# A change to a kernel

A Trainium2 kernel in Tile for eight cores. Each change is traced through the code before it is run; then its result is given, and at the end why.

## The kernel

This version passes the check below.

~~~python
import concourse.bass as bass
import concourse.tile as tile
from concourse import mybir
from concourse.masks import make_identity
from concourse.kernels.custom_comms.mesh import tile_mesh_allgather_device
F32 = mybir.dt.float32
BF = mybir.dt.bfloat16
ALU = mybir.AluOpType
ACTF = mybir.ActivationFunctionType
AX = mybir.AxisListType
NT = 4
def input_shard_spec():
    sh = ("core_a", "core_b", "hbm")
    return {"x": (sh, None, None), "ctx_512": (sh, None, None)}
def kernel(tc, ins, outs):
    nc = tc.nc
    x, ctx = ins["x"], ins["ctx_512"]
    Wqkv, bqkv = ins["L0_attn_Wqkv_w"], ins["L0_attn_Wqkv_b"]
    Wo, bo = ins["L0_attn_out_w"], ins["L0_attn_out_b"]
    gw = ins["L0_ffn_gate_w"]
    bgu, bdn = ins["L0_ffn_base_gate_up"], ins["L0_ffn_base_down"]
    egu, edn = ins["L0_ffn_expert_gate_up"], ins["L0_ffn_expert_down"]
    out = outs[0]
    NB = 2
    with (
        tc.sbuf_pool(name="const", bufs=1) as cp,
        tc.sbuf_pool(name="wt", bufs=1) as wp,
        tc.sbuf_pool(name="work", bufs=2) as sp,
        tc.sbuf_pool(name="pp", bufs=8) as ppool,
        tc.psum_pool(name="psb", bufs=6) as psb,
        tc.psum_pool(name="psy", bufs=2) as psy,
    ):
        def bank(shape, dt):
            return psb.tile(shape, dt, name="b")
        xb = cp.tile([128, NB, 256], BF, name="xb")
        nc.sync.dma_start(out=xb[:], in_=x.rearrange("b p d -> p b d"))
        wq_s = cp.tile([128, 2, 256], BF, name="wq_s")
        nc.scalar.dma_start(out=wq_s[:], in_=Wqkv[0:256, :].rearrange("(c p) d -> p c d", p=128))
        wkv_s = cp.tile([32, 256], BF, name="wkv_s")
        nc.sync.dma_start(out=wkv_s[:], in_=Wqkv[256:288, :])
        ident = cp.tile([128, 128], BF, name="ident")
        make_identity(nc, ident[:])
        brow = cp.tile([128, 288], BF, name="brow")
        borow = cp.tile([128, 256], BF, name="borow")
        nc.vector.memset(brow[:], 0.0)
        nc.vector.memset(borow[:], 0.0)
        nc.scalar.dma_start(out=brow[0:1, :], in_=bqkv.rearrange("(o e) -> o e", o=1))
        cb_s = cp.tile([128, NB, 64], BF, name="cb_s")
        nc.sync.dma_start(out=cb_s[:], in_=ctx.rearrange("b p d -> p b d"))
        wo_s = cp.tile([128, 2, 256], BF, name="wo_s")
        nc.sync.dma_start(out=wo_s[:], in_=Wo.rearrange("(c p) d -> p c d", p=128))
        gw_s = cp.tile([128, 2, 8], BF, name="gw_s")
        nc.sync.dma_start(out=gw_s[:], in_=gw.rearrange("(c p) e -> p c e", p=128))
        nc.sync.dma_start(out=borow[0:1, :], in_=bo.rearrange("(o e) -> o e", o=1))
        gus, dns = [], []
        for e in range(9):
            g = wp.tile([128, 2, 1024], BF, name=f"gu{e}")
            d = wp.tile([128, 4, 256], BF, name=f"dn{e}")
            gs = bgu if e == 0 else egu[e - 1]
            ds = bdn if e == 0 else edn[e - 1]
            nc.sync.dma_start(out=g[:], in_=gs.rearrange("(c p) n -> p c n", p=128))
            nc.sync.dma_start(out=d[:], in_=ds.rearrange("(c p) n -> p c n", p=128))
            gus.append(g)
            dns.append(d)
        onesr = cp.tile([128, 256], BF, name="onesr")
        nc.vector.memset(onesr[:], 0.0)
        nc.vector.memset(onesr[0:1, :], 1.0)
        mhalf = cp.tile([128, 1], F32, name="mhalf")
        nc.vector.memset(mhalf[:], -0.5)
        mpads = []
        for i in range(4):
            mp_ = cp.tile([128, 128], BF, name=f"mpad{i}")
            nc.vector.memset(mp_[:], 0.0)
            mpads.append(mp_)
        vA = cp.tile([128, NB, 17], BF, name="vA")
        nc.vector.memset(vA[:], 1.0)
        WkP = cp.tile([128, 2, 2, 128], BF, name="WkP")
        nc.vector.memset(WkP[:], 0.0)
        bkP = cp.tile([128, 2, 128], BF, name="bkP")
        nc.vector.memset(bkP[:], 0.0)
        vX = []
        for b in range(NB):
            v_ = cp.tile([128, 8, 9], BF, name=f"vX{b}")
            nc.vector.memset(v_[:], 1.0)
            vX.append(v_)
        NEG = -1.0e30
        mk = cp.tile([128, 2, 128], BF, name="mk")
        nc.gpsimd.memset(mk[:], 0.0)
        nc.gpsimd.affine_select(out=mk[:, 0, :], in_=mk[:, 0, :], pattern=[[-1, 128]],
                                compare_op=ALU.is_ge, fill=NEG, base=0, channel_multiplier=1)
        nc.gpsimd.affine_select(out=mk[:, 1, :], in_=mk[:, 1, :], pattern=[[1, 128]],
                                compare_op=ALU.is_ge, fill=NEG, base=0, channel_multiplier=-1)
        cpads = []
        for b in range(NB):
            cpad = cp.tile([128, 2, 4, 128], BF, name=f"cpad{b}")
            nc.gpsimd.memset(cpad[:], 0.0)
            cpads.append(cpad)
        identf = cp.tile([128, 128], F32, name="identf")
        nc.gpsimd.tensor_copy(out=identf[:], in_=ident[:])
        xT = cp.tile([128, 2, 256], BF, name="xT")
        ps = bank([128, 2, 256], BF)
        for b in range(NB):
            for dc in range(2):
                nc.tensor.transpose(ps[:, dc, b * 128:(b + 1) * 128], xb[:, b, dc * 128:(dc + 1) * 128], ident[:])
        nc.scalar.copy(out=xT[:], in_=ps[:])
        WT = cp.tile([128, 2, 288], BF, name="WT")
        ps = bank([128, 2, 288], BF)
        for dc in range(2):
            nc.tensor.transpose(ps[:, dc, 256:288], wkv_s[:, dc * 128:(dc + 1) * 128], ident[0:32, 0:32])
            for c in range(2):
                nc.tensor.transpose(ps[:, dc, c * 128:(c + 1) * 128], wq_s[:, c, dc * 128:(dc + 1) * 128], ident[:])
        nc.vector.tensor_copy(out=WT[:], in_=ps[:])
        for gi in range(2):
            nc.vector.tensor_copy(
                out=WkP[:, :, gi, :].rearrange("p c (j r) -> p c j r", j=4)[:, :, :, gi * 16:gi * 16 + 16],
                in_=WT[:, :, 256:272].unsqueeze(2).to_broadcast([128, 2, 4, 16]))
            nc.gpsimd.tensor_copy(
                out=bkP[:, gi, :].rearrange("p (j r) -> p j r", j=4)[:, :, gi * 16:gi * 16 + 16],
                in_=brow[:, 256:272].unsqueeze(1).to_broadcast([128, 4, 16]))
        qTs, kPs = [], []
        for b in range(NB):
            tb = slice(b * 128, (b + 1) * 128)
            qT = cp.tile([128, 2, 128], BF, name=f"qT{b}")
            ps = bank([128, 2, 128], F32)
            for c in range(2):
                for dc in range(2):
                    nc.tensor.matmul(ps[:, c, :], lhsT=WT[:, dc, c * 128:(c + 1) * 128], rhs=xT[:, dc, tb], start=(dc == 0), stop=False)
                nc.tensor.matmul(ps[:, c, :], lhsT=brow[:, c * 128:(c + 1) * 128], rhs=onesr[:, tb], start=False, stop=True)
            nc.scalar.copy(out=qT[:], in_=ps[:])
            kP = cp.tile([128, 2, 128], BF, name=f"kP{b}")
            ps = bank([128, 2, 128], F32)
            for gi in range(2):
                for dc in range(2):
                    nc.tensor.matmul(ps[:, gi, :], lhsT=WkP[:, dc, gi, :], rhs=xT[:, dc, tb], start=(dc == 0), stop=False)
                nc.tensor.matmul(ps[:, gi, :], lhsT=bkP[:, gi, :], rhs=onesr[:, tb], start=False, stop=True)
            nc.vector.tensor_copy(out=kP[:], in_=ps[:])
            qTs.append(qT)
            kPs.append(kP)
        sel1 = cp.tile([128, 4], F32, name="sel1")
        nc.vector.tensor_reduce(out=sel1[:], in_=ident[:].rearrange("p (j r) -> p r j", j=4)[:, 0:4, :],
                                axis=AX.X, op=ALU.add)
        sel = cp.tile([128, 4, 128], BF, name="sel")
        nc.gpsimd.tensor_copy(out=sel[:], in_=sel1[:].unsqueeze(2).to_broadcast([128, 4, 128]))
        ps = bank([128, NB, 16], F32)
        for b in range(NB):
            for dc in range(2):
                nc.tensor.matmul(ps[:, b, :], lhsT=xT[:, dc, b * 128:(b + 1) * 128], rhs=WT[:, dc, 272:288], start=(dc == 0), stop=False)
            nc.tensor.matmul(ps[:, b, :], lhsT=onesr[:, 0:128], rhs=brow[:, 272:288], start=False, stop=True)
        nc.scalar.copy(out=vA[:, :, 0:16], in_=ps[:])
        nblk = [0]
        def attn_block(qf, kf, scale, masked):
            mpad = mpads[nblk[0] % 4]
            nblk[0] += 1
            Ss = []
            for hf in range(2):
                tl = [bank([128, 4, 128], F32) for _ in range(2)]
                if masked:
                    for jj in range(2):
                        nc.tensor.matmul(tl[jj][:], lhsT=ident[:],
                                         rhs=mk[:, 0, :].unsqueeze(1).to_broadcast([128, 4, 128]),
                                         start=True, stop=False, skip_group_check=True)
                for u in range(4):
                    for jj in range(2):
                        j = hf * 2 + jj
                        nc.tensor.matmul(tl[jj][:, u, :], lhsT=qf(j, u), rhs=kf(j, u), start=not masked, stop=True,
                                         skip_group_check=True)
                for jj in range(2):
                    j = hf * 2 + jj
                    nc.vector.tensor_reduce(out=mpad[:, 32 * j:32 * j + 4], in_=tl[jj][:], axis=AX.X, op=ALU.max, negate=True)
            P = []
            for hf in range(2):
                mps = bank([128, 128], BF)
                hs = slice(64 * hf, 64 * hf + 64)
                nc.tensor.transpose(mps[hs, :], mpad[:, hs], ident[:])
                mT = sp.tile([128, 128], BF, name=f"mT{hf}")
                nc.vector.tensor_copy(out=mT[hs, :], in_=mps[hs, :])
                tl = [bank([128, 4, 128], F32) for _ in range(2)]
                if masked:
                    for jj in range(2):
                        nc.tensor.matmul(tl[jj][:], lhsT=ident[:],
                                         rhs=mk[:, 1, :].unsqueeze(1).to_broadcast([128, 4, 128]),
                                         start=True, stop=False, skip_group_check=True)
                for u in range(4):
                    for jj in range(2):
                        j = hf * 2 + jj
                        nc.tensor.matmul(tl[jj][:, u, :], lhsT=kf(j, u), rhs=qf(j, u), start=(not masked and u == 0), stop=False,
                                         skip_group_check=True)
                for u in range(4):
                    for jj in range(2):
                        j = hf * 2 + jj
                        nc.tensor.matmul(tl[jj][:, u, :], lhsT=sel[32 * j:32 * j + 32, u, :],
                                         rhs=mT[32 * j:32 * j + 32, :], start=False, stop=True,
                                         skip_group_check=True)
                for jj in range(2):
                    pt = ppool.tile([128, 4, 128], BF, name="P")
                    nc.scalar.activation(out=pt[:], in_=tl[jj][:], func=ACTF.Exp, scale=scale)
                    P.append(pt)
            return P
        def ln_stats(xp):
            st = sp.tile([128, 6], F32, name="st")
            nc.vector.bn_stats(out=st[:], in_=xp)
            mv = sp.tile([128, 2], F32, name="mv")
            nc.vector.bn_aggr(out=mv[:], in_=st[:])
            ve = sp.tile([128, 1], F32, name="ve")
            nc.vector.tensor_scalar_add(out=ve[:], in0=mv[:, 1:2], scalar1=1e-5)
            rs = sp.tile([128, 1], F32, name="rs")
            nc.gpsimd.tensor_tensor(out=rs[:], in0=ve[:], in1=mhalf[:], op=ALU.pow)
            return mv, rs
        def normalize(eng, o, xp, mv, rs):
            eng.tensor_scalar(out=o, in0=xp, scalar1=mv[:, 0:1], scalar2=rs[:], op0=ALU.subtract, op1=ALU.mult)
        gwf = cp.tile([128, 2, 8], F32, name="gwf")
        gcs = cp.tile([128, 8], F32, name="gcs")
        onesf = cp.tile([128, 128], F32, name="onesf")
        WoT = cp.tile([128, 2, 256], BF, name="WoT")
        x2Ts = [cp.tile([128, 2, 128], BF, name=f"x2T{b}") for b in range(NB)]
        xss = [cp.tile([128, 8, 2, 128], BF, name=f"xs{b}") for b in range(NB)]
        x2h = [cp.tile([128, 256], BF, name=f"x2h{b}") for b in range(NB)]
        x2l = [cp.tile([128, 256], BF, name=f"x2l{b}") for b in range(NB)]
        kX = [cp.tile([128, 2, 4, 128], BF, name=f"kX{b}") for b in range(NB)]
        def self_attn(b):
            qT, kP = qTs[b], kPs[b]
            P = attn_block(
                lambda j, u: qT[32 * j:32 * j + 32, u // 2, :],
                lambda j, u: kP[32 * j:32 * j + 32, u % 2, :], 0.25, True)
            pv = psy.tile([128, 16, 17], F32, name="y")
            for j in range(4):
                for u in range(4):
                    h = 8 * (u // 2) + 2 * j + u % 2
                    nc.tensor.matmul(pv[:, h, :], lhsT=P[j][:, u, :], rhs=vA[:, b, :], start=True, stop=True)
            rec = sp.tile([128, 16], F32, name="rec")
            nc.vector.reciprocal(out=rec[:], in_=pv[:, :, 16])
            cx = sp.tile([128, 16, 16], BF, name="cx")
            nc.vector.tensor_tensor(out=cx[:], in0=pv[:, :, 0:16], in1=rec[:].unsqueeze(2).to_broadcast([128, 16, 16]), op=ALU.mult)
            ps = bank([128, 2, 128], BF)
            cxf = cx[:].rearrange("p h d -> p (h d)")
            for dc in range(2):
                nc.tensor.transpose(ps[:, dc, :], cxf[:, dc * 128:(dc + 1) * 128], ident[:])
            cT = sp.tile([128, 2, 128], BF, name="cT")
            nc.vector.tensor_copy(out=cT[:], in_=ps[:])
            ao = psy.tile([128, 256], F32, name="y")
            nc.tensor.matmul(ao[:], lhsT=onesr[:, 0:128], rhs=borow[:], start=True, stop=False)
            nc.tensor.matmul(ao[:], lhsT=ident[:], rhs=xb[:, b, :], start=False, stop=False)
            for dc in range(2):
                nc.tensor.matmul(ao[:], lhsT=cT[:, dc, :], rhs=WoT[:, dc, :], start=False, stop=(dc == 1))
            mv, rs = ln_stats(ao[:])
            x1b = sp.tile([128, 256], BF, name="x1b")
            normalize(nc.vector, x1b[:], ao[:], mv, rs)
            ps = bank([128, 2, 128], BF)
            for dc in range(2):
                nc.tensor.transpose(ps[:, dc, :], x1b[:, dc * 128:(dc + 1) * 128], ident[:])
            x1T = sp.tile([128, 2, 128], BF, name="x1T")
            nc.vector.tensor_copy(out=x1T[:], in_=ps[:])
            nmr = sp.tile([128, 1], F32, name="nmr")
            nc.vector.tensor_scalar(out=nmr[:], in0=mv[:, 0:1], scalar1=rs[:], scalar2=-1.0, op0=ALU.mult, op1=ALU.mult)
            x1 = sp.tile([128, 256], F32, name="x1")
            nc.scalar.activation(out=x1[:], in_=ao[:], func=ACTF.Identity, bias=nmr[:], scale=rs[:])
            return x1T, x1
        def cross_attn(b, x1T, x1):
            pv = psy.tile([128, 32, 9], F32, name="y")
            for c in range(2):
                P = attn_block(
                    lambda j, u: x1T[32 * j:32 * j + 32, c, :],
                    lambda j, u: kX[b][32 * j:32 * j + 32, c, u, :], 8.0 ** -0.5, False)
                for j in range(4):
                    for u in range(4):
                        g = 4 * c + j
                        nc.tensor.matmul(pv[:, 4 * g + u, :], lhsT=P[j][:, u, :], rhs=vX[b][:, g, :], start=True, stop=True)
            rec = sp.tile([128, 32], F32, name="rec2")
            nc.vector.reciprocal(out=rec[:], in_=pv[:, :, 8])
            xo = sp.tile([128, 32, 8], F32, name="xo")
            nc.vector.tensor_tensor(out=xo[:], in0=pv[:, :, 0:8], in1=rec[:].unsqueeze(2).to_broadcast([128, 32, 8]), op=ALU.mult)
            xp = sp.tile([128, 256], F32, name="xp")
            nc.vector.tensor_tensor(out=xp[:], in0=xo[:].rearrange("p h d -> p (h d)"), in1=x1[:], op=ALU.add)
            ps = bank([128, 2, 128], F32)
            for dc in range(2):
                nc.tensor.transpose(ps[:, dc, :], xp[:, dc * 128:(dc + 1) * 128], identf[:])
            xpT = sp.tile([128, 2, 128], F32, name="xpT")
            nc.scalar.copy(out=xpT[:], in_=ps[:])
            lp = bank([128, 8], F32)
            for dc in range(2):
                nc.tensor.matmul(lp[:], lhsT=xpT[:, dc, :], rhs=gwf[:, dc, :], start=(dc == 0), stop=(dc == 1))
            mv, rs = ln_stats(xp[:])
            normalize(nc.vector, x2h[b][:], xp[:], mv, rs)
            ps = bank([128, 2, 128], BF)
            for dc in range(2):
                nc.tensor.transpose(ps[:, dc, :], x2h[b][:, dc * 128:(dc + 1) * 128], ident[:])
            nc.scalar.copy(out=x2Ts[b][:], in_=ps[:])
            nmean = sp.tile([128, 1], F32, name="nmean")
            nc.vector.tensor_scalar_mul(out=nmean[:], in0=mv[:, 0:1], scalar1=-1.0)
            lg = sp.tile([128, 8], F32, name="lg")
            nc.vector.scalar_tensor_tensor(out=lg[:], in0=gcs[:], scalar=nmean[:], in1=lp[:], op0=ALU.mult, op1=ALU.add)
            m8 = sp.tile([128, 8], F32, name="m8")
            nc.vector.max(out=m8[:], in_=lg[:])
            dl = sp.tile([128, 8], F32, name="dl")
            nc.vector.tensor_scalar(out=dl[:], in0=lg[:], scalar1=m8[:, 0:1], scalar2=rs[:], op0=ALU.subtract, op1=ALU.mult)
            ex = sp.tile([128, 8], F32, name="ex")
            nc.scalar.activation(out=ex[:], in_=dl[:], func=ACTF.Exp)
            ws = sp.tile([128, 8], F32, name="ws")
            wsum = sp.tile([128, 1], F32, name="wsum")
            nc.vector.scalar_tensor_tensor(out=ws[:], in0=lg[:], scalar=m8[:, 1:2], in1=ex[:], op0=ALU.is_ge, op1=ALU.mult, accum_out=wsum[:])
            wr = sp.tile([128, 1], F32, name="wr")
            nc.vector.reciprocal(out=wr[:], in_=wsum[:])
            cmb = sp.tile([128, 8], BF, name="cmb")
            nc.vector.tensor_scalar_mul(out=cmb[:], in0=ws[:], scalar1=wr[:])
            for hf in range(2):
                ps = bank([128, 4, 128], F32)
                for e in range(4):
                    ee = hf * 4 + e
                    nc.tensor.matmul(ps[:, e, :], lhsT=cmb[:, ee:ee + 1].to_broadcast([128, 128]), rhs=ident[:], start=True, stop=True)
                cbT = sp.tile([128, 4, 128], BF, name="cbT")
                nc.scalar.copy(out=cbT[:], in_=ps[:])
                for e in range(4):
                    ee = hf * 4 + e
                    eng = nc.vector if ee < 3 else nc.gpsimd
                    eng.tensor_tensor(out=xss[b][:, ee, :, :], in0=x2Ts[b][:],
                                      in1=cbT[:, e, :].unsqueeze(1).to_broadcast([128, 2, 128]), op=ALU.mult)
            x2f = sp.tile([128, 256], F32, name="x2f")
            normalize(nc.gpsimd, x2f[:], xp[:], mv, rs)
            nc.gpsimd.tensor_tensor(out=x2l[b][:], in0=x2f[:], in1=x2h[b][:], op=ALU.subtract)
        x1s = {}
        for b in range(NB):
            if b == 0:
                ps = bank([128, 2, 256], BF)
                for dc in range(2):
                    for c in range(2):
                        nc.tensor.transpose(ps[:, dc, c * 128:(c + 1) * 128], wo_s[:, c, dc * 128:(dc + 1) * 128], ident[:])
                nc.scalar.copy(out=WoT[:], in_=ps[:])
            for gi in range(4):
                nc.gpsimd.tensor_copy(
                    out=cpads[b][:, :, gi, :].rearrange("p c (j r) -> p c j r", j=4)[:, :, :, gi * 8:gi * 8 + 8],
                    in_=cb_s[:, b, :].rearrange("p (c j d) -> p c j d", c=2, j=4))
            nc.gpsimd.tensor_copy(out=vX[b][:, :, 0:8], in_=cb_s[:, b, :].rearrange("p (g d) -> p g d", g=8))
            ps = bank([128, 8, 128], BF)
            for i in range(8):
                nc.tensor.transpose(ps[:, i, :], cpads[b][:, i // 4, i % 4, :], ident[:])
            nc.scalar.copy(out=kX[b][:], in_=ps[:].rearrange("p (c g) t -> p c g t", c=2))
        nc.gpsimd.tensor_copy(out=gwf[:], in_=gw_s[:])
        nc.gpsimd.memset(onesf[:], 1.0)
        ps = bank([128, 8], F32)
        for dc in range(2):
            nc.tensor.matmul(ps[:], lhsT=onesf[:], rhs=gwf[:, dc, :], start=(dc == 0), stop=(dc == 1))
        nc.scalar.copy(out=gcs[:], in_=ps[:])
        for b in range(NB):
            x1s[b] = self_attn(b)
        for b in range(NB):
            cross_attn(b, *x1s[b])
        mines = [cp.tile([128, 256], BF, name=f"mine{b}") for b in range(NB)]
        everys = [cp.tile([128, 8, 256], BF, name=f"every{b}") for b in range(NB)]
        for b in range(NB):
            y = psy.tile([128, 256], F32, name="y")
            nc.tensor.matmul(y[:], lhsT=ident[:], rhs=x2h[b][:], start=True, stop=False)
            nc.tensor.matmul(y[:], lhsT=ident[:], rhs=x2l[b][:], start=False, stop=False)
            for e in range(9):
                g = bank([128, 4, 128], F32)
                u = bank([128, 4, 128], F32)
                for ch in range(4):
                    for dc in range(2):
                        nc.tensor.matmul(g[:, ch, :], lhsT=gus[e][:, dc, ch * 128:ch * 128 + 128], rhs=x2Ts[b][:, dc, :], start=(dc == 0), stop=(dc == 1))
                for ch in range(4):
                    co = 512 + ch * 128
                    for dc in range(2):
                        r = x2Ts[b][:, dc, :] if e == 0 else xss[b][:, e - 1, dc, :]
                        nc.tensor.matmul(u[:, ch, :], lhsT=gus[e][:, dc, co:co + 128], rhs=r, start=(dc == 0), stop=(dc == 1))
                sg = sp.tile([128, 4, 128], BF, name="sg")
                h = sp.tile([128, 4, 128], BF, name="h")
                if b == 0 and e < NT:
                    th = sp.tile([128, 4, 128], BF, name="th")
                    nc.scalar.activation(out=th[:], in_=g[:], func=ACTF.Tanh, scale=0.5)
                    gh = sp.tile([128, 4, 128], F32, name="gh")
                    nc.scalar.activation(out=gh[:], in_=g[:], func=ACTF.Copy, scale=0.5)
                    nc.vector.scalar_tensor_tensor(out=sg[:], in0=th[:], scalar=1.0, in1=gh[:], op0=ALU.add, op1=ALU.mult)
                else:
                    nc.scalar.activation(out=sg[:], in_=g[:], func=ACTF.Silu)
                nc.vector.tensor_tensor(out=h[:], in0=u[:], in1=sg[:], op=ALU.mult)
                for ch in range(4):
                    nc.tensor.matmul(y[:], lhsT=h[:, ch, :], rhs=dns[e][:, ch, :], start=False, stop=(e == 8 and ch == 3))
            mv, rs = ln_stats(y[:])
            normalize(nc.vector, mines[b][:], y[:], mv, rs)
            tile_mesh_allgather_device(tc, everys[b][:], mines[b][:], "R p f -> S p R f", replica_groups=[list(range(8))])
            nc.sync.dma_start(out=out.rearrange("(r b) p d -> b p r d", b=NB)[b], in_=everys[b][:])
~~~

## The check

Each version is built for the chip and then run in the instruction-level simulator with its race detector on. The run must end, and the outputs must be finite and agree with the reference within bounds. A version can fail by a data race, a semaphore race, a deadlock, NaN or inf, wrong values, a read of memory that it has not written, or a refusal by the build. The simulator fills memory that was never written with NaN and refuses most reads of bytes that still belong to an earlier tile. Tile gives a tile its slot at its first write; tiles of one tag take their slots in the order in which the code first writes them, while other ready work may be reordered; a deadlock over slots is found when the kernel is built.

## Change 1, to the kernel above

~~~diff
--- before.py
+++ after.py
@@ -4,11 +4,12 @@
 from concourse.masks import make_identity
 from concourse.kernels.custom_comms.mesh import tile_mesh_allgather_device
 F32 = mybir.dt.float32
+I32 = mybir.dt.int32
 BF = mybir.dt.bfloat16
 ALU = mybir.AluOpType
 ACTF = mybir.ActivationFunctionType
 AX = mybir.AxisListType
-NT = 4
+SELF_LIM, CTX_LIM, X1_LIM = 279.0, 324.0, 121.0
 def input_shard_spec():
     sh = ("core_a", "core_b", "hbm")
     return {"x": (sh, None, None), "ctx_512": (sh, None, None)}
@@ -90,6 +91,10 @@
                                 compare_op=ALU.is_ge, fill=NEG, base=0, channel_multiplier=1)
         nc.gpsimd.affine_select(out=mk[:, 1, :], in_=mk[:, 1, :], pattern=[[1, 128]],
                                 compare_op=ALU.is_ge, fill=NEG, base=0, channel_multiplier=-1)
+        mk01 = cp.tile([128, 128], BF, name="mk01")
+        nc.gpsimd.memset(mk01[:], 1.0)
+        nc.gpsimd.affine_select(out=mk01[:], in_=mk01[:], pattern=[[1, 128]],
+                                compare_op=ALU.is_ge, fill=0.0, base=0, channel_multiplier=-1)
         cpads = []
         for b in range(NB):
             cpad = cp.tile([128, 2, 4, 128], BF, name=f"cpad{b}")
@@ -148,7 +153,7 @@
             nc.tensor.matmul(ps[:, b, :], lhsT=onesr[:, 0:128], rhs=brow[:, 272:288], start=False, stop=True)
         nc.scalar.copy(out=vA[:, :, 0:16], in_=ps[:])
         nblk = [0]
-        def attn_block(qf, kf, scale, masked):
+        def attn_block_max(qf, kf, scale, masked):
             mpad = mpads[nblk[0] % 4]
             nblk[0] += 1
             Ss = []
@@ -196,32 +201,89 @@
                     nc.scalar.activation(out=pt[:], in_=tl[jj][:], func=ACTF.Exp, scale=scale)
                     P.append(pt)
             return P
+        def attn_block(qf, kf, scale, masked, safe):
+            if not safe:
+                return attn_block_max(qf, kf, scale, masked)
+            P = []
+            for hf in range(2):
+                tl = [bank([128, 4, 128], F32) for _ in range(2)]
+                for u in range(4):
+                    for jj in range(2):
+                        j = hf * 2 + jj
+                        nc.tensor.matmul(tl[jj][:, u, :], lhsT=kf(j, u), rhs=qf(j, u), start=True, stop=True,
+                                         skip_group_check=True)
+                for jj in range(2):
+                    pt = ppool.tile([128, 4, 128], BF, name="P")
+                    nc.scalar.activation(out=pt[:], in_=tl[jj][:], func=ACTF.Exp, scale=scale)
+                    if masked:
+                        nc.vector.tensor_tensor(out=pt[:], in0=pt[:], in1=mk01[:].unsqueeze(1).to_broadcast([128, 4, 128]), op=ALU.mult)
+                    P.append(pt)
+            return P
         def ln_stats(xp):
             st = sp.tile([128, 6], F32, name="st")
             nc.vector.bn_stats(out=st[:], in_=xp)
             mv = sp.tile([128, 2], F32, name="mv")
             nc.vector.bn_aggr(out=mv[:], in_=st[:])
-            ve = sp.tile([128, 1], F32, name="ve")
-            nc.vector.tensor_scalar_add(out=ve[:], in0=mv[:, 1:2], scalar1=1e-5)
             rs = sp.tile([128, 1], F32, name="rs")
-            nc.gpsimd.tensor_tensor(out=rs[:], in0=ve[:], in1=mhalf[:], op=ALU.pow)
+            nc.gpsimd.tensor_scalar(out=rs[:], in0=mv[:, 1:2], scalar1=1e-5, scalar2=-0.5, op0=ALU.add, op1=ALU.pow)
             return mv, rs
         def normalize(eng, o, xp, mv, rs):
             eng.tensor_scalar(out=o, in0=xp, scalar1=mv[:, 0:1], scalar2=rs[:], op0=ALU.subtract, op1=ALU.mult)
+        F6 = cp.tile([128, 6], F32, name="F6")
+        lim = cp.tile([128, 6], F32, name="lim")
+        nc.gpsimd.memset(lim[:, 0:2], SELF_LIM)
+        nc.gpsimd.memset(lim[:, 2:4], CTX_LIM)
+        nc.gpsimd.memset(lim[:, 4:6], X1_LIM)
+        h16 = cp.tile([128, 8], BF, name="h16")
+        h8 = cp.tile([128, 16], BF, name="h8")
+        nc.vector.tensor_reduce(out=h16[:], in_=ident[:].rearrange("p (h d) -> p h d", d=16), axis=AX.X, op=ALU.max)
+        nc.vector.tensor_reduce(out=h8[:], in_=ident[:].rearrange("p (h d) -> p h d", d=8), axis=AX.X, op=ALU.max)
+        def check_self(b):
+            sq = sp.tile([128, 3, 128], BF, name="sq")
+            nc.gpsimd.tensor_tensor(out=sq[:, 0:2, :], in0=qTs[b][:], in1=qTs[b][:], op=ALU.mult)
+            nc.gpsimd.tensor_tensor(out=sq[:, 2, :], in0=kPs[b][:, 0, :], in1=kPs[b][:, 0, :], op=ALU.mult)
+            ps = bank([128, 17], F32)
+            for c in range(2):
+                nc.tensor.matmul(ps[:, 8 * c:8 * c + 8], lhsT=sq[:, c, :], rhs=h16[:], start=True, stop=True)
+            nc.tensor.matmul(ps[:, 16:17], lhsT=sq[:, 2, :], rhs=h16[:, 0:1], start=True, stop=True)
+            nc.vector.tensor_reduce(out=F6[:, b:b + 1], in_=ps[:], axis=AX.X, op=ALU.max)
+            cq = sp.tile([128, 64], F32, name="cq")
+            nc.gpsimd.tensor_tensor(out=cq[:], in0=cb_s[:, b, :], in1=cb_s[:, b, :], op=ALU.mult)
+            cn = sp.tile([128, 8], F32, name="cn")
+            nc.vector.tensor_reduce(out=cn[:], in_=cq[:].rearrange("p (g d) -> p g d", d=8), axis=AX.X, op=ALU.add)
+            nc.vector.tensor_reduce(out=F6[:, 2 + b:3 + b], in_=cn[:], axis=AX.X, op=ALU.max)
+        def check_cross(b, x1T):
+            sq = sp.tile([128, 3, 128], BF, name="sq")
+            nc.gpsimd.tensor_tensor(out=sq[:, 0:2, :], in0=x1T[:], in1=x1T[:], op=ALU.mult)
+            ps = bank([128, 32], F32)
+            for c in range(2):
+                nc.tensor.matmul(ps[:, 16 * c:16 * c + 16], lhsT=sq[:, c, :], rhs=h8[:], start=True, stop=True)
+            nc.vector.tensor_reduce(out=F6[:, 4 + b:5 + b], in_=ps[:], axis=AX.X, op=ALU.max)
+        def check_all():
+            ok = sp.tile([128, 6], F32, name="ok")
+            nc.vector.tensor_tensor(out=ok[:], in0=F6[:], in1=lim[:], op=ALU.is_le)
+            ps = bank([1, 6], F32)
+            nc.tensor.matmul(ps[:], lhsT=onesf[:, 0:1], rhs=ok[:], start=True, stop=True)
+            cnt = cp.tile([1, 1], I32, name="cnt")
+            cf = sp.tile([1, 1], F32, name="cf")
+            nc.vector.tensor_reduce(out=cf[:], in_=ps[:], axis=AX.X, op=ALU.add)
+            nc.vector.tensor_copy(out=cnt[:], in_=cf[:])
+            return cnt
         gwf = cp.tile([128, 2, 8], F32, name="gwf")
         gcs = cp.tile([128, 8], F32, name="gcs")
         onesf = cp.tile([128, 128], F32, name="onesf")
         WoT = cp.tile([128, 2, 256], BF, name="WoT")
         x2Ts = [cp.tile([128, 2, 128], BF, name=f"x2T{b}") for b in range(NB)]
         xss = [cp.tile([128, 8, 2, 128], BF, name=f"xs{b}") for b in range(NB)]
+        x2Hs = [cp.tile([128, 2, 128], BF, name=f"x2H{b}") for b in range(NB)]
         x2h = [cp.tile([128, 256], BF, name=f"x2h{b}") for b in range(NB)]
         x2l = [cp.tile([128, 256], BF, name=f"x2l{b}") for b in range(NB)]
         kX = [cp.tile([128, 2, 4, 128], BF, name=f"kX{b}") for b in range(NB)]
-        def self_attn(b):
+        def self_attn(b, safe):
             qT, kP = qTs[b], kPs[b]
             P = attn_block(
                 lambda j, u: qT[32 * j:32 * j + 32, u // 2, :],
-                lambda j, u: kP[32 * j:32 * j + 32, u % 2, :], 0.25, True)
+                lambda j, u: kP[32 * j:32 * j + 32, u % 2, :], 0.25, True, safe)
             pv = psy.tile([128, 16, 17], F32, name="y")
             for j in range(4):
                 for u in range(4):
@@ -255,12 +317,12 @@
             x1 = sp.tile([128, 256], F32, name="x1")
             nc.scalar.activation(out=x1[:], in_=ao[:], func=ACTF.Identity, bias=nmr[:], scale=rs[:])
             return x1T, x1
-        def cross_attn(b, x1T, x1):
+        def cross_attn(b, x1T, x1, safe):
             pv = psy.tile([128, 32, 9], F32, name="y")
             for c in range(2):
                 P = attn_block(
                     lambda j, u: x1T[32 * j:32 * j + 32, c, :],
-                    lambda j, u: kX[b][32 * j:32 * j + 32, c, u, :], 8.0 ** -0.5, False)
+                    lambda j, u: kX[b][32 * j:32 * j + 32, c, u, :], 8.0 ** -0.5, False, safe)
                 for j in range(4):
                     for u in range(4):
                         g = 4 * c + j
@@ -285,6 +347,7 @@
             for dc in range(2):
                 nc.tensor.transpose(ps[:, dc, :], x2h[b][:, dc * 128:(dc + 1) * 128], ident[:])
             nc.scalar.copy(out=x2Ts[b][:], in_=ps[:])
+            nc.gpsimd.tensor_scalar(out=x2Hs[b][:], in0=x2Ts[b][:], scalar1=0.5, scalar2=None, op0=ALU.mult)
             nmean = sp.tile([128, 1], F32, name="nmean")
             nc.vector.tensor_scalar_mul(out=nmean[:], in0=mv[:, 0:1], scalar1=-1.0)
             lg = sp.tile([128, 8], F32, name="lg")
@@ -312,7 +375,7 @@
                 for e in range(4):
                     ee = hf * 4 + e
                     eng = nc.vector if ee < 3 else nc.gpsimd
-                    eng.tensor_tensor(out=xss[b][:, ee, :, :], in0=x2Ts[b][:],
+                    eng.tensor_tensor(out=xss[b][:, ee, :, :], in0=x2Hs[b][:],
                                       in1=cbT[:, e, :].unsqueeze(1).to_broadcast([128, 2, 128]), op=ALU.mult)
             x2f = sp.tile([128, 256], F32, name="x2f")
             normalize(nc.gpsimd, x2f[:], xp[:], mv, rs)
@@ -340,13 +403,9 @@
         for dc in range(2):
             nc.tensor.matmul(ps[:], lhsT=onesf[:], rhs=gwf[:, dc, :], start=(dc == 0), stop=(dc == 1))
         nc.scalar.copy(out=gcs[:], in_=ps[:])
-        for b in range(NB):
-            x1s[b] = self_attn(b)
-        for b in range(NB):
-            cross_attn(b, *x1s[b])
         mines = [cp.tile([128, 256], BF, name=f"mine{b}") for b in range(NB)]
         everys = [cp.tile([128, 8, 256], BF, name=f"every{b}") for b in range(NB)]
-        for b in range(NB):
+        def ffn(b, tanh):
             y = psy.tile([128, 256], F32, name="y")
             nc.tensor.matmul(y[:], lhsT=ident[:], rhs=x2h[b][:], start=True, stop=False)
             nc.tensor.matmul(y[:], lhsT=ident[:], rhs=x2l[b][:], start=False, stop=False)
@@ -359,22 +418,35 @@
                 for ch in range(4):
                     co = 512 + ch * 128
                     for dc in range(2):
-                        r = x2Ts[b][:, dc, :] if e == 0 else xss[b][:, e - 1, dc, :]
+                        r = x2Hs[b][:, dc, :] if e == 0 else xss[b][:, e - 1, dc, :]
                         nc.tensor.matmul(u[:, ch, :], lhsT=gus[e][:, dc, co:co + 128], rhs=r, start=(dc == 0), stop=(dc == 1))
-                sg = sp.tile([128, 4, 128], BF, name="sg")
                 h = sp.tile([128, 4, 128], BF, name="h")
-                if b == 0 and e < NT:
-                    th = sp.tile([128, 4, 128], BF, name="th")
-                    nc.scalar.activation(out=th[:], in_=g[:], func=ACTF.Tanh, scale=0.5)
-                    gh = sp.tile([128, 4, 128], F32, name="gh")
-                    nc.scalar.activation(out=gh[:], in_=g[:], func=ACTF.Copy, scale=0.5)
-                    nc.vector.scalar_tensor_tensor(out=sg[:], in0=th[:], scalar=1.0, in1=gh[:], op0=ALU.add, op1=ALU.mult)
-                else:
-                    nc.scalar.activation(out=sg[:], in_=g[:], func=ACTF.Silu)
+                th = sp.tile([128, 4, 128], F32, name="th")
+                nc.scalar.activation(out=th[:], in_=g[:], func=ACTF.Tanh, scale=0.5)
+                sg = sp.tile([128, 4, 128], F32, name="sg")
+                nc.vector.scalar_tensor_tensor(out=sg[:], in0=th[:], scalar=1.0, in1=g[:], op0=ALU.add, op1=ALU.mult)
                 nc.vector.tensor_tensor(out=h[:], in0=u[:], in1=sg[:], op=ALU.mult)
                 for ch in range(4):
                     nc.tensor.matmul(y[:], lhsT=h[:, ch, :], rhs=dns[e][:, ch, :], start=False, stop=(e == 8 and ch == 3))
             mv, rs = ln_stats(y[:])
             normalize(nc.vector, mines[b][:], y[:], mv, rs)
+        def send(b):
             tile_mesh_allgather_device(tc, everys[b][:], mines[b][:], "R p f -> S p R f", replica_groups=[list(range(8))])
             nc.sync.dma_start(out=out.rearrange("(r b) p d -> b p r d", b=NB)[b], in_=everys[b][:])
+        for b in range(NB):
+            x1s[b] = self_attn(b, True)
+        for b in range(NB):
+            check_self(b)
+        for b in range(NB):
+            cross_attn(b, *x1s[b], True)
+            check_cross(b, x1s[b][0])
+        cnt = check_all()
+        ffn(0, True)
+        nsafe = nc.values_load(cnt[0:1, 0:1], min_val=0, max_val=768)
+        with tc.If(nsafe < 768):
+            for b in range(NB):
+                cross_attn(b, *self_attn(b, False), False)
+            ffn(0, True)
+        send(0)
+        ffn(1, True)
+        send(1)
~~~

### Trace

1. The hunks in order.
 - `I32` and three limits replace `NT`.
 - `mk01` [128,128] BF is a 0/1 mask in `cp`.
 - The old block becomes `attn_block_max`; the new `attn_block` takes `safe` and uses two "b" banks per half and four "P" tiles.
 - `ln_stats` drops `ve` and does add and pow in one GpSimd op.
 - `F6`, `lim`, `h16`, `h8`, `check_self`, `check_cross` and `check_all` are new, with tags sq, cq, cn, ok, cf and cnt.
 - `x2Hs` holds half of `x2Ts` and feeds `xss` and the up product.
 - `ffn` and `send` become functions; tanh is used everywhere, with F32 `th` and `sg`.
 - The tail computes, counts the checks, and redoes the work under `tc.If`.

2. Does the 0/1 mask keep the right triangle? The safe block computes `lhsT=kf, rhs=qf`, so partitions are keys and columns are queries. `mk01` keeps 1 where `-p + i >= 0`, query i at or after key p. At p=0 the whole row stays; at p=64 columns 64..127 stay; at p=127 only column 127. That is the triangle of `mk[:, 1, :]`. The multiply writes `pt` over itself on identical addresses, reading two SBUF inputs that both start at partition 0, before the `pv` matmuls read it.

3. PSUM in the safe block. For hf=0, jj=0,1 means j=0,1, rows 0..31 and 32..63, into `tl[0]` and `tl[1]`, separate banks. For hf=1 the rows are 64..95 and 96..127, again with one bank per row tile. So no two row tiles write one bank. Each u writes columns 128u..128u+127 with `start=True, stop=True`. The Trainium skill says such a start clears written bits over the bank but not data, and nothing here accumulates later, so earlier columns survive. The output is 512 fp32, exactly one bank.

4. Can Exp without a maximum overflow? If both self norms squared are at most 279, the scaled score is at most 279·0.25 = 69.75. For cross, sqrt(324·121) = 198, and 198/2.828 is about 70. e^70 is about 2.5e30, which fits bf16 and fp32 range, as does a sum over 128 keys. The masked part is finite times 0. The reciprocals of sums stay inside fp32 as well, the smallest sum being near e^-70. Beyond the limits the fallback recomputes. Whether the drawn data exceed them is not shown; a first pass that overflows would be replaced, but its intermediate inf might be noticed.

5. Do the checks cover the right norms? `h16[p,h]` is the maximum of `ident` over 16 columns, so it is 1 for p in 16h..16h+15. Matmul with `sq[:, c, :]` gives [128 tokens, 8 heads] into columns 0..7 and 8..15. For k, `kP` block gi=0 holds k in rows 0..15 of each 32 and zero in rows 16..31; `h16[:, 0:1]` sums rows 0..15, the whole 16-wide key. All 17 columns are written before the reduce. `h8` gives 16 groups of 8 per c, filling 32 columns. `check_cross` writes only `sq[:, 0:2, :]` and reads only c=0,1. `F6` columns are b, 2+b and 4+b, that is 0..5, all written before `ok`. `lim` has six columns written by three memsets.

6. Count and load. `onesf` is filled by `nc.gpsimd.memset(onesf[:], 1.0)` before `check_all` is called. `ok` is fp32 0/1, and the matmul [128,1] by [128,6] gives column sums up to 128; their sum is at most 768, matching the threshold and `max_val=768`. The reduce reads `ps` into `cf`, the copy converts to int32 `cnt`, and `values_load` reads SBUF. Both operands of the matmul are fp32. The load has `cnt` as a tracked tile; its inner code is not printed.

7. Operand legality. The new GpSimd ops read `mk01`, `mv`, `qTs`, `kPs`, `cb_s`, `x1T` and `x2Ts`, all SBUF; none touches PSUM. The `scalar_tensor_tensor` reads `th` from SBUF and `g` from PSUM, and the product `h` reads only `u` from PSUM, so each has one PSUM input. Narrow reduces into `h16` and `h8` use max over 0/1 values, which lose nothing; the adds go to F32. Pow in a GpSimd `tensor_scalar` with an immediate is a new form; the Trainium skill does not say whether it is accepted, while the base form used pow on the same engine through two tensors. This stays a small doubt for the build.

8. Is the halving consistent? silu(g) = 0.5·g·(1+tanh(g/2)). `sg` is (tanh(g/2)+1)·g, twice silu. `u` comes from `x2Hs` for e=0 and from `xss`, built from `x2Hs`, for e=1..8, so it is half. The gate uses unhalved `x2Ts`. The product is right for the first, middle and last expert. Multiplying by 0.5 in bf16 is exact. The residual still uses `x2h` and `x2l`. `x2Hs` is written in `cross_attn` before `xss` reads it.

9. Slots by hand. `x1T` and `x1` have two slots: self_attn 0 and 1 fill both, each is last read by its cross call and `check_cross`. The If's self_attn(0) is the third write and comes after both uses. P: four per block of eight slots, each four read by `pv` before two blocks later. "y": cross holds one `pv` across both c while nothing else in that call takes "y". `lp` lives across one more "b" tile of six. In `ffn`, `y` holds one psy slot, `g` and `u` two banks. `sq` sees four allocations over two slots, each finished in its own call. No tile outlives its number of successors, so no slot cycle appears.

10. The If. Inside, `mpads` indices go 0, 1, 2, 3, 0, 1, all memset earlier; mT0 and mT1 are only written there and read only in the rows `hs` that were written. `ffn(0)` has run before, so when the branch is skipped `mines[0]` and the x2 tiles are already complete. When taken, both b are rewritten and `mines[0]` is redone before `send(0)`; `ffn(1)` reads `x2h[1]` afterwards from either path. Nothing written only inside is read after. Tile schedules the block as one unit and derives its waits, so the write-after-read on `x2Ts` against the first `ffn(0)` is covered by tracking.

11. Order of collectives: `send(0)`, then `send(1)`, identical on every core whichever branch it takes, with distinct `everys` tiles. Space growth is a few KiB beside weights of 9·6144 = 55,296 bytes, so no near limit.

12. No fault follows from the printed lines. The riskiest new access is the runtime count and the conditional redo; it closes on `max_val=768` against 6·128 and on `ffn(0, True)` having filled `mines[0]` before the branch. Left over are the immediate pow form and unseen data sizes. The forecast is a pass.

Verdict before the run: it passes the check (chance of passing: 80 in 100).

### Result

The version was refused by the build.

~~~text
AssertionError: tensor_scalar on nc.gpsimd: op0=add and op1=pow must each be one of bypass, add, subtract, mult, max, min, is_equal, is_gt, is_ge, is_le, is_lt, the Pool engine's TENSOR_SCALAR op set (neuron-cc: NCC_IXCG966 "Instruction engine check failed (Pool)"; a bit-vector op pair is a Vector-engine-only form there, NCC_IBIR766). not_equal and the bit-vector ops run on nc.vector.tensor_scalar; divide, pow, mod and abs_max on neither engine's tensor_scalar
~~~

## Trying a fix

The message refuses `tensor_scalar` on `nc.gpsimd` with `op0=add` and `op1=pow`: `pow` is outside the Pool set, and the text says that neither engine's `tensor_scalar` takes it. The only such call is the one in `ln_stats`, where the change folded `ve` and the power into one instruction with immediates 1e-5 and -0.5. Step 7 left this form as a doubt. A repair has to supply (variance + 1e-5) to the power -0.5 without `pow` in a `tensor_scalar`. Moving the call to `nc.vector` would meet the same refusal. The base computed the add on `nc.vector` and the power by `nc.gpsimd.tensor_tensor` with `mhalf`, which is still allocated and filled with -0.5. The other GpSimd `tensor_scalar` calls, in `normalize` and for `x2Hs`, use only `subtract` and `mult`.

~~~diff
--- before.py
+++ after.py
@@ -226,5 +226,7 @@
             nc.vector.bn_aggr(out=mv[:], in_=st[:])
             rs = sp.tile([128, 1], F32, name="rs")
-            nc.gpsimd.tensor_scalar(out=rs[:], in0=mv[:, 1:2], scalar1=1e-5, scalar2=-0.5, op0=ALU.add, op1=ALU.pow)
+            ve = sp.tile([128, 1], F32, name="ve")
+            nc.vector.tensor_scalar_add(out=ve[:], in0=mv[:, 1:2], scalar1=1e-5)
+            nc.gpsimd.tensor_tensor(out=rs[:], in0=ve[:], in1=mhalf[:], op=ALU.pow)
             return mv, rs
         def normalize(eng, o, xp, mv, rs):
~~~

The refused instruction is gone, and the two that replace it are the pair that built and ran in the version that passed. The tag `ve` returns with two slots of 32 bytes per partition, each tile read once right after its write, so no slot cycle or space problem follows. The remaining risk is a fault that the early refusal hid, chiefly in the runtime count, the redo under `tc.If`, or an overflow before it. That risk is moderate. Chance of passing: 80 in 100.

The patched version passed the check.

The run confirms that the two-instruction form builds, that the rest of the change, the `tc.If` redo included, builds, and that the patched version passes in the simulator; the patched version was not run on a chip. The printed result does not show whether any core took the branch, so the pass shows that the redo builds, not that its arm ran. The patch cures the fault for the check. It gives up one part of the change, the fused add and power in `ln_stats`, and keeps everything else. The printed code shows no other `tensor_scalar` with `pow` to mend.

## Why change 1 failed

The deciding rule comes from the build's message: the set of allowed ops belongs to the instruction kind on its engine, and both ops of a Pool `tensor_scalar` have to be in that set. Before the change, these lines were protected by their form: the add stood alone in `nc.vector.tensor_scalar_add`, and the power went through `tensor_tensor` with a tensor exponent.

On a chip. The build refuses this version, so no program exists and nothing reaches a chip.

The trace in hindsight. Step 7 reached the right line and weighed it wrongly. It called pow in a GpSimd `tensor_scalar` "a new form", noted that the base used "pow on the same engine through two tensors", and left "a small doubt for the build". The change deletes a working two-instruction pair and puts pow into another instruction kind, and no other `tensor_scalar` printed on either engine uses pow: `normalize` uses subtract and mult, and `nmr` uses mult twice. That absence was evidence worth more than a small doubt, though the op set itself is stated by the message and could not be read from the kernel.

Step 12 then set "No fault follows from the printed lines" beside the same open point, and ranked the conditional redo as riskiest. The patched version keeps that redo and passes. The counts in steps 5, 6, 10 and 11 recount correctly.

To carry over. When a change moves an ALU op to another instruction kind or another engine, as here from `tensor_tensor` into a two-op `tensor_scalar`, check each op against the op set of that instruction on that engine; `pow` passing in GpSimd's `tensor_tensor` does not make it legal in `tensor_scalar`.
